# A change to a kernel

A Trainium2 kernel in raw Bass. Each change is traced through the code before it is run; then its result is given, and at the end why.

## The inputs

From the reference program:

~~~python
kernel_name = 'mk_adaln_ffn_d2_seqx_r4_0c89f5'
~~~

The reference program's inputs, by name, type and shape:

~~~text
x: float32 [4, 512, 512]
fside_BxSxS_0: float32 [4, 512, 512]
cond_512: float32 [4, 128]
L0_cond_w: float32 [512]
L0_cond_u: float32 [512]
L0_ffn_gate_w: float32 [8, 512]
L0_ffn_router_bias: float32 [8]
L0_ffn_W1: float32 [8, 512, 352]
L0_ffn_W3: float32 [8, 512, 352]
L0_ffn_W2: float32 [8, 352, 512]
L0_ffn_sw1: float32 [704, 512]
L0_ffn_sw3: float32 [704, 512]
L0_ffn_sw2: float32 [512, 704]
L1_cond_w: float32 [512]
L1_cond_u: float32 [512]
L1_ffn_gate_w: float32 [14, 512]
L1_ffn_cls_w: float32 [14, 512]
L1_ffn_extra_scale: float32 [14]
L1_ffn_extra_bias: float32 [14]
L1_ffn_wg: float32 [14, 352, 512]
L1_ffn_wu: float32 [14, 352, 512]
L1_ffn_wd: float32 [14, 512, 352]
L1_ffn_sg: float32 [704, 512]
L1_ffn_su: float32 [704, 512]
L1_ffn_sd: float32 [512, 704]
~~~

## The kernel

This version passes the check below. Parts that the changes do not touch are left out, as marked.

~~~python
from contextlib import ExitStack
import math
import numpy as np
import concourse.bass as bass
from concourse import mybir
P = 128
B, T, D = 4, 512, 512
N = B * T
NT = N // P
C = D // P
F = 352
FC = -(-F // P)
EXPERTS = (8, 14)
K = 2
SLOTS = tuple(N * K // P + e for e in EXPERTS)
UP = C * 2 * F
WC = UP + FC * D
PIECES = ((0, UP // 2), (UP // 2, UP), (UP, WC))
NP, UPP = len(PIECES), 2
UP_PIECES, DOWN_PIECES = range(UPP), range(UPP, NP)
EM, SM = max(EXPERTS), max(SLOTS)
LAYERS = len(EXPERTS)
NW = LAYERS * B * C
AHEAD_X = 4
SLOT_UNITS = (NT * 2 + EXPERTS[0] - 4) // 4
SLOT_ROUNDS = SLOT_UNITS // 2
LATE = (3, 2, 2)
assert NW // 2 + SLOT_UNITS + sum(LATE) == NW and SLOT_UNITS % 2
E30 = float(np.float32(np.exp(np.float32(30.0))))
BITS = 2.0 ** 23
CURVE = 1.0 / math.log(2.0) * 2.0 ** (1.0 - 1.0 / math.log(2.0))
SEED_SCALE = -math.log(2.0) / BITS
SEED_BIAS = 127.0 * math.log(2.0) - 0.5 * math.log(CURVE)
T_LO, T_HI = CURVE ** -0.5, CURVE ** 0.5
T_MID, T_HALF = (T_LO + T_HI) / 2, (T_HI - T_LO) / 2
CUBIC = np.polynomial.Chebyshev([0, 0, 0, 0, 1], domain=[T_LO, T_HI]).convert(kind=np.polynomial.Polynomial, domain=[-1, 1]).coef
CUBIC = -CUBIC[1:] / CUBIC[0]
FACTOR = -float(CUBIC[3])
ROOTS = np.polynomial.polynomial.polyroots(CUBIC)
REAL_ROOT = float(max(ROOTS, key=lambda r: r.real).real)
PAIR = min(ROOTS, key=lambda r: r.real)
CENTRE, RISE = float(PAIR.real), float(PAIR.imag) ** 2
POINTS, STEPS = 21, ((1,), (2, 3), (4, 5), (6,), (7, 8))
def unit_at(l, b, q):
    count = C if l == 0 else (*LATE, 0)[b]
    first = b * C + C if l == 0 else NW - sum(LATE[b:])
    if b == B - 1 or not 0 <= q < POINTS:
        return None, None
    stride = POINTS // count
    return (first + q // stride, q % stride) if q // stride < count and q % stride < len(STEPS) else (None, None)
def build(nc, x, kt, cond, wdec, ub, gates, bias, scale1, wts, out):
    f32, i32, f32r = mybir.dt.float32, mybir.dt.int32, mybir.dt.float32r
    ALU, ACT, AX = mybir.AluOpType, mybir.ActivationFunctionType, mybir.AxisListType
    ds = bass.ds
    ctx = ExitStack()
    with ctx:
        def sb(name, shape, dt=f32):
            return ctx.enter_context(nc.sbuf_tensor(name, shape, dt))
        def ps(name):
            return ctx.enter_context(nc.psum_tensor(name, [P, 512], f32))
        def sem(name):
            return ctx.enter_context(nc.semaphore(name))
        base_d = nc.dram_tensor("base_d", [N + P, D], f32, kind="Internal").ap()
        x1_d = nc.dram_tensor("x1_d", [N + P, D], f32, kind="Internal").ap()
# ... lines 65 to 71 left out
        before = sb("before", [P, P])
# ... lines 73 to 92 left out
        wl = sb("wl", [P, LAYERS, C])
        ul = sb("ul", [P, NW])
        dec = sb("dec", [P, LAYERS, B, C])
        osc = sb("osc", [P, LAYERS, B, C])
# ... lines 97 to 121 left out
        def in_slot(l):
            n = SLOTS[l]
            return flat_ratio[:, K * NT * P:K * NT * (P + 2 * n)].rearrange("p (k a s) -> p k a s", k=K * NT, a=2)
# ... lines 125 to 127 left out
        CHANGED, ORD, UPCODE, DOWNCODE, OTHER, BUF = range(6)
# ... lines 129 to 134 left out
        XT, GT, Y, LG = ps("XT"), ps("GT"), ps("Y"), ps("LG")
        params_in = sem("params_in")
        wkv_p_in = sem("wkv_p_in")
        xacc_in = [sem(f"xacc_in{t}") for t in range(NT)]
        consts = sem("consts")
        spare_zero = sem("spare_zero")
        dw_in = [sem(f"dw_in{p}") for p in range(NP)]
# ... lines 142 to 178 left out
        U = [0, 2 * NT + SLOTS[0]]
        X = [0, 2 * NT + SLOTS[0]]
        V = [0, NT + SLOTS[0]]
        W = [0, 3 * NP]
        def static_buffer(m):
            return WC if m // NP % 3 == 1 else 0
        PARTS = {0: (("fin", 1),), 1: (("x", 0),), 2: (("fin", 2),), 3: (("x", 1),), 4: (("fin", 3),),
                 5: (("x", 2),), 7: (("fin", 4), ("x", 3))}
        LAST = {0: (("fin", 1), ("fin", 2), ("fin", 3))}
        AHEAD = 5
        def parts(b, k):
            table = LAST if b == B - 1 else PARTS
            before_k = sum(len(table.get(i, ())) for i in range(k))
            return [(kind, j, b * 8 + (AHEAD + before_k + n)) for n, (kind, j) in enumerate(table.get(k, ()))]
        block = ctx.enter_context(nc.Block())
        @block.sync
        def _(sp):
            def load_w(l, e, p, loaded):
                lo, hi = PIECES[p]
                sp.dma_start(raw[:, lo:hi], wts[l][ds(e, 1), :, lo:hi].rearrange("e p n -> (e p) n")).then_inc(loaded[p], 16)
            def load_x(l, t):
                sp.dma_start(xacc[:, t, :], (x, x1_d)[l][t * P:(t + 1) * P, :]).then_inc(xacc_in[t], 16)
            def store_base(l, t, q):
                sp.wait_ge(xT_sb, q + (2 * NT * l + 1))
                sp.dma_start(base_d[t * P:(t + 1) * P, :], btok[t % 2][:, :]).then_inc(base_out[t % 2], 16)
            def store_acc(l, t):
                sp.wait_ge(y_added, NT * l + t + 2)
                sp.dma_start(acc_d[l][t * P:(t + 1) * P, :], xacc[:, t, :]).then_inc(acc_out, 16)
            def load_ahead(l, s, pieces):
                changed = sp.value_load(tab[0:1, CHANGED, ds(s, 1)])
                with sp.If(changed > 0):
                    o = sp.value_load(tab[0:1, ORD, ds(s, 1)], min_val=0, max_val=EM - 1)
                    e = sp.value_load(chosen[0:1, ds(o + 2, 1)], min_val=0, max_val=EXPERTS[l] - 1)
                    for p in pieces:
                        sp.wait_ge(ex_lo[l], o * NP + (p + 2))
                        load_w(l, e, p, ex_in[l])
            for l in range(LAYERS):
                E, NS = EXPERTS[l], SLOTS[l]
# ... lines 217 to 242 left out
                if l == 0:
                    sp.wait_ge(consts, 1)
                    for d in (base_d, *acc_d):
                        sp.dma_start(d[N:N + P, :], zrow[:, :]).then_inc(spare_zero, 16)
# ... lines 247 to 265 left out
                with sp.Fori(0, NS - 1) as s:
                    load_ahead(l, s, DOWN_PIECES)
                    load_ahead(l, s + 1, UP_PIECES)
                load_ahead(l, NS - 1, DOWN_PIECES)
            sp.wait_ge(y_out, 16 * (SLOTS[0] + SLOTS[1]))
            sp.wait_ge(acc_out, 16 * NT * LAYERS)
            sp.wait_ge(spare_zero, 48)
        @block.gpsimd
        def _(pool):
            for n in range(2):
                pool.dma_start(kb[n][:, :], kt[n, :, :]).then_inc(k_in[n], 16)
            nc.gpsimd.memset(zrow[:, :], 0.0).then_inc(consts, 1)
            nc.gpsimd.memset(ones[:, :], 1.0).then_inc(consts, 1)
            nc.gpsimd.memset(ident[:, :], 0.0).then_inc(consts, 1)
            pool.wait_ge(consts, 3)
            nc.gpsimd.affine_select(out=ident[:, :], in_=ident[:, :], compare_op=ALU.not_equal, fill=1.0, base=0,
                                    pattern=[[-1, P]], channel_multiplier=1).then_inc(consts, 1)
            nc.gpsimd.affine_select(out=before[:, :], in_=ones[:, :], compare_op=ALU.is_gt, fill=0.0, base=0,
                                    pattern=[[1, P]], channel_multiplier=-1).then_inc(consts, 1)
            def iota(dst, pattern, base=0, by_row=0):
                nc.gpsimd.iota(dst, pattern, base=base, channel_multiplier=by_row,
                               allow_small_or_imprecise_dtypes=True).then_inc(consts, 1)
            iota(iota_e[:, :], [[1, EM]])
            iota(rows_j[:, :], [[P, NT]])
# ... lines 290 to 294 left out
            def clamp(n, par):
                pool.wait_ge(exp_k, n + 1)
                pool.sem_inc(pool_on, 1)
                nc.gpsimd.tensor_scalar(ek[par][:, :], ek[par][:, :], E30, None, ALU.min).then_inc(min_k, 1)
                pool.wait_ge(exp_u, n + 1)
                pool.sem_inc(pool_on, 1)
                nc.gpsimd.tensor_scalar(euk[par][:, :], euk[par][:, :], E30, None, ALU.min).then_inc(min_u, 1)
            def products(n, par, load=True):
                pool.wait_ge(min_k, n + 1)
                if not (isinstance(n, int) and n == 0):
                    pool.wait_ge(wkv, n)
                pool.wait_ge(scaled, n + 1)
                nc.gpsimd.tensor_tensor(ekv[:, :], ek[par][:, :], kb[par][:, :], ALU.mult).then_inc(kv, 1)
                pool.wait_ge(min_u, n + 1)
                nc.gpsimd.tensor_tensor(eukv[:, :], euk[par][:, :], kb[par][:, :], ALU.mult).then_inc(ukv, 1)
                if load:
                    pool.wait_ge(ukv, n + 1)
                    pool.wait_ge(kv, n + 1)
                    pool.dma_start(kb[par][:, :], kt[ds(n + 2, 1), :, :].rearrange("n p t -> (n p) t")).then_inc(k_in[par], 16)
            def add_den(n, par):
                pool.wait_ge(min_u, n + 1)
                pool.wait_ge(den_sum, n + 1)
                nc.gpsimd.tensor_tensor(rec[:, :], rec[:, :], euk[par][:, :], ALU.add).then_inc(den, 1)
            def add_num(n):
                pool.wait_ge(num_sum, n + 1)
                pool.wait_ge(ukv, n + 1)
                nc.gpsimd.tensor_tensor(fwd[:, :], fwd[:, :], eukv[:, :], ALU.add).then_inc(num, 1)
            def seed_num(n):
                pool.wait_ge(num, n + 1)
                pool.wait_ge(seeded, n + 1)
                nc.gpsimd.tensor_tensor(fwd[:, :], fwd[:, :], seed[:, :], ALU.mult).then_inc(seeded_num, 1)
            def gather(l, s):
# ... lines 327 to 334 left out
                if l == 0 and s == 0:
                    pool.wait_ge(spare_zero, 48)
                nc.gpsimd.indirect_dma_start(xs[s % AHEAD_X], None, base_d[:, :],
                                             bass.IndirectOffsetOnAxis(ap=slot_i[:, s:s + 1], axis=0)).then_inc(xs_in[s % AHEAD_X], 16)
            def add_rows(l, s):
                pool.wait_ge(y_copied, l * SLOTS[0] + s + 1)
                if s == 0:
                    pool.wait_ge(acc_out, 16 * NT * (l + 1))
                if l or s:
                    pool.wait_ge(y_out, 16 * (l * SLOTS[0] + s))
                nc.gpsimd.indirect_dma_start(acc_d[l][:, :], bass.IndirectOffsetOnAxis(ap=slot_i[:, s:s + 1], axis=0),
                                             yb[s % 2][:, :], None, compute_op=ALU.add).then_inc(y_out, 16)
            clamp(0, 0)
            for n in range(NW // 2):
                products(n, n % 2)
                add_den(n, n % 2)
                add_num(n)
                seed_num(n)
                clamp(n + 1, (n + 1) % 2)
            for l in range(LAYERS):
                NS = SLOTS[l]
                for s in range(AHEAD_X):
                    gather(l, s)
                for s in range(NS):
                    if s + AHEAD_X < NS:
                        gather(l, s + AHEAD_X)
                    if s:
                        add_rows(l, s - 1)
                    n, k = NW // 2 + (s - 2) // 4, (s - 2) % 4
                    if l == 0 and 2 <= s < 2 + 4 * SLOT_UNITS:
                        if k == 0:
                            products(n, n % 2, load=n + 2 < NW)
                        elif k == 1:
                            add_den(n, n % 2)
                        elif k == 2:
                            add_num(n)
                            seed_num(n)
                        elif k == 3:
                            clamp(n + 1, (n + 1) % 2)
                add_rows(l, NS - 1)
                if l == 0:
                    for n in range(NW - sum(LATE), NW):
                        products(n, n % 2, load=n + 2 < NW)
                        add_den(n, n % 2)
                        add_num(n)
                        seed_num(n)
                        if n + 1 < NW:
                            clamp(n + 1, (n + 1) % 2)
            o = pool.value_load(tab[0:1, ORD, NS - 1:NS], min_val=0, max_val=EM - 1)
            for p in range(NP):
                pool.wait_ge(ex_in[LAYERS - 1][p], o * 16 + 32)
                pool.sem_inc(raw_landed, 1)
        flat_osc = osc[:, :, :, :].rearrange("p l b c -> p (l b c)")
        @block.scalar
        def _(act):
            def exps(n, par):
                act.wait_ge(k_in[par], 16 * (n // 2 + 1) if isinstance(n, int) else n * 8 + (16 - 8 * par))
                if not (isinstance(n, int) and n < 2):
                    act.wait_ge(wkv, n - 1)
                nc.scalar.activation(ek[par][:, :], kb[par][:, :], ACT.Exp).then_inc(exp_k, 1)
                nc.scalar.activation(euk[par][:, :], kb[par][:, :], ACT.Exp, bias=ul[:, ds(n, 1)]).then_inc(exp_u, 1)
                if isinstance(n, int) and n == 0:
                    act.wait_ge(consts, 1)
                    act.wait_ge(osc_known, 1)
                nc.scalar.activation(kb[par][:, :], kb[par][:, :], ACT.Copy, scale=flat_osc[:, ds(n, 1)]).then_inc(scaled, 1)
            def make_seed(n):
                act.wait_ge(den_ok, n + 1)
                nc.scalar.activation(seed[:, :], rec[:, :].bitcast(i32), ACT.Exp, bias=seed_bias[:, :], scale=SEED_SCALE).then_inc(seeded, 1)
            def square(n):
                act.wait_ge(t_known, n + 1)
                nc.scalar.activation(bwd[:, 0:T], rec[:, :], ACT.Square, bias=centre[:, :]).then_inc(squared, 1)
            def wkv_point(l, b, q):
                n, step = unit_at(l, b, q)
                if step == 2:
                    make_seed(n)
                    if n + 1 < NW:
                        exps(n + 1, (n + 1) % 2)
                if step == 3:
                    square(n)
            def part(l, kind, t, j, q):
                if kind == "x":
                    act.wait_ge(xT_ps, q + (X[l] + 1))
                    if t >= 4:
                        act.wait_ge(x_lo, t + (V[l] - 3))
                    nc.scalar.activation(bT[j], XT[:, :], ACT.Tanh, scale=0.5).then_inc(xT_sb, 1)
                else:
                    act.wait_ge(xT_ps, q + (X[l] + 1))
                    par = j % 2
                    if t >= 2:
                        act.wait_ge(base_out[par], 16 * (l * NT // 2 + t // 2))
                    elif l:
                        act.wait_ge(y_out, 16 * SLOTS[0])
                    elif t == 1:
                        act.wait_ge(spare_zero, 48)
                    nc.scalar.activation(btok[par][:, :], XT[:, :], ACT.Copy).then_inc(xT_sb, 1)
            def split_tile(l, t, j):
                act.wait_ge(bT_sb, t + (NT * l + 1))
                if t >= 2:
                    act.wait_ge(h3_ps, t * 2 + (U[l] - 1))
                elif l:
                    act.wait_ge(h3_ps, U[l])
                nc.scalar.activation(xTh[j % 2][:, :], bT[j % 4], ACT.Copy).then_inc(x_hi, 1)
            def silu(u, par):
                act.wait_ge(h1_ps, u + 1)
                nc.scalar.activation(g[par][:, 0:F], h1[par][:, 0:F], ACT.Silu).then_inc(silu_sb, 1)
            def split_g(u):
                act.wait_ge(gT_ps, u + 1)
                nc.scalar.activation(gTh[:, :], GT[:, 0:FC * P], ACT.Copy).then_inc(gT_hi, 1)
            def split_slot(l, s, par):
                act.wait_ge(xT_ps, s + (X[l] + 2 * NT + 1))
                if isinstance(s, int) and s == 0:
                    act.wait_ge(h3_ps, U[l] + 2 * NT - 2)
                else:
                    act.wait_ge(h3_ps, s + (U[l] + 2 * NT - 1))
                nc.scalar.activation(xTh[par][:, :], XT[:, :], ACT.Copy).then_inc(x_hi, 1)
            def copy_y(l, s, par, first=False):
                act.wait_ge(unit_done, U[l] + 2 * NT + s + 1)
                if first:
                    act.wait_ge(base_out[par], 16 * (NT // 2) * (l + 1))
                    act.wait_ge(slots_known, l + 1)
                else:
                    act.wait_ge(y_out, 16 * l * SLOTS[0] + 16 * (s - 1))
                nc.scalar.activation(yb[par][:, :], Y[:, :], ACT.Copy, scale=slot_w[:, ds(s, 1)]).then_inc(y_copied, 1)
            def static_hi(m):
                p, (lo, hi), at = m % NP, PIECES[m % NP], static_buffer(m)
                act.wait_ge(dw_in[p], 16 * (m // NP + 1))
                nc.scalar.activation(w_hi[:, at + lo:at + hi], raw[:, lo:hi], ACT.Copy).then_inc(dw_hi, 1)
            def changed(s):
                return act.value_load(tab[0:1, CHANGED, ds(s, 1)])
            def split_w(l, s, pieces, is_changed):
                with act.If(is_changed > 0):
                    o = act.value_load(tab[0:1, ORD, ds(s, 1)], min_val=0, max_val=EM - 1)
                    at = act.value_load(tab[0:1, OTHER, ds(s, 1)], min_val=0, max_val=WC)
                    for p in pieces:
                        lo, hi = PIECES[p]
                        act.wait_ge(ex_in[l][p], o * 16 + 16)
                        act.sem_inc(act_on, 1)
                        nc.scalar.activation(w_hi[:, ds(at + lo, hi - lo)], raw[:, lo:hi], ACT.Copy).then_inc(ex_hi[l], 1)
            act.wait_ge(wkv_p_in, 48)
            nc.scalar.activation(wl[:, :, :], wl[:, :, :], ACT.Exp).then_inc(astep, 1)
            act.wait_ge(astep, 1)
            nc.scalar.activation(wl[:, :, :], wl[:, :, :], ACT.Exp, scale=-1.0).then_inc(astep, 1)
            act.wait_ge(step, 1)
            nc.scalar.activation(tf[:, :], tf[:, :], ACT.Tanh, scale=0.5).then_inc(astep, 1)
            for n in range(2):
                exps(n, n)
            make_seed(0)
            square(0)
            for l in range(LAYERS):
                NS = SLOTS[l]
                if l:
                    act.wait_ge(unit_done, U[l])
                    for m in range(NP):
                        static_hi(W[l] + m)
                    for t in range(4):
                        part(l, "x", t, t, t)
                else:
                    for m in range(NP):
                        static_hi(m)
                    exps(2, 0)
                    make_seed(1)
                    square(1)
                    for t in range(2):
                        part(l, "x", t, t, t)
                    for m in range(NP, 2 * NP - 1):
                        static_hi(m)
                    exps(3, 1)
                    make_seed(2)
                    square(2)
                    for t in range(2, 4):
                        part(l, "x", t, t, t)
                    static_hi(2 * NP - 1)
                    exps(4, 0)
                    make_seed(3)
                    square(3)
                split_tile(l, 0, 0)
                part(l, "fin", 0, 0, 4)
                silu(U[l], 0)
                if l:
                    for m in range(NP, 2 * NP):
                        static_hi(W[l] + m)
                def batch(b):
                    for k in range(8):
                        u = b * 8 + (U[l] + k)
                        last = b == B - 1
                        todo = parts(b, k)
                        if k == 7 and not last:
                            split_tile(l, b * 4 + 4, 4)
                        split_g(u)
                        wkv_point(l, b, 3 * k - 1)
                        if k in (0, 2, 4):
                            split_tile(l, b * 4 + (1 + k // 2), 1 + k // 2)
                        if k == 7 and not last:
                            kind, j, q = todo[0]
                            part(l, kind, b * 4 + 4, j, q)
                        if not (last and k == 7):
                            silu(u + 1, (k + 1) % 2)
                        wkv_point(l, b, 3 * k)
                        for kind, j, q in (todo[1:] if k == 7 else todo):
                            part(l, kind, b * 4 + (j if kind == "fin" else 4 + j), j, q)
                        wkv_point(l, b, 3 * k + 1)
                        if last and k == 0:
                            route(l)
                def route(l):
                    n = NT * EXPERTS[l]
                    act.wait_ge(rt_dve, 3 * l + 1)
                    if l == 0:
                        nc.scalar.activation(rB[:, 0:n], rA[:, 0:n], ACT.Tanh, scale=0.5).then_inc(rt_act, 1)
                    else:
                        nc.scalar.activation(rB[:, 0:n].rearrange("p (t e) -> p t e", t=NT),
                                             rA[:, 0:2 * n].rearrange("p (t e) -> p t e", t=NT)[:, :, EM:], ACT.Tanh, scale=0.5).then_inc(rt_act, 1)
                        act.wait_ge(rt_dve, 6)
                        nc.scalar.activation(rB[:, 0:n], rB[:, 0:n], ACT.Exp).then_inc(rt_act, 1)
                for b in range(B):
                    batch(b)
                act.wait_ge(unit_done, U[l] + 2 * NT - 1)
                for m in range(2 * NP, 3 * NP):
                    static_hi(W[l] + m)
                for s in range(2):
                    split_slot(l, s, s)
                u0 = U[l] + 2 * NT
                silu(u0, 0)
                def slot(s, par, up=True, ahead=True, first=False, seeds=None, squares=None):
                    here = changed(s)
                    if up:
                        next_one = changed(s + 1)
                    split_g(s + u0)
                    split_w(l, s, DOWN_PIECES, here)
                    if up:
                        silu(s + (u0 + 1), 1 - par)
                    if seeds is not None:
                        n, at = seeds
                        make_seed(n)
                        exps(n + 1, 1 - at)
                    if squares is not None:
                        square(squares)
                    if up:
                        split_w(l, s + 1, UP_PIECES[:1], next_one)
                    if ahead:
                        split_slot(l, s + 2, par)
                    if up:
                        split_w(l, s + 1, UP_PIECES[1:], next_one)
                    copy_y(l, s, par, first)
                split_w(l, 0, UP_PIECES, changed(0))
                for s in range(2):
                    slot(s, s, first=True)
                if l == 0:
                    with act.Fori(0, SLOT_ROUNDS) as i:
                        for k in range(8):
                            n = i * 2 + (NW // 2 + k // 4)
                            slot(i * 8 + (2 + k), k % 2, seeds=(n, k // 4) if k % 4 == 2 else None, squares=n if k % 4 == 3 else None)
                    for k in range(4):
                        n = NW // 2 + SLOT_UNITS - 1
                        slot(2 + 8 * SLOT_ROUNDS + k, k % 2, seeds=(n, 0) if k == 2 else None, squares=n if k == 3 else None)
                    done = 2 + 4 * SLOT_UNITS
                else:
                    done = 2
                if l:
                    with act.Fori(done // 2, NS // 2 - 1) as i:
                        for k in range(2):
                            slot(i * 2 + k, k)
                slot(NS - 2, 0, ahead=False)
                slot(NS - 1, 1, up=False, ahead=False)
        @block.vector
        def _(dve):
            done = {"n": 0}
            def link(ins):
                done["n"] += 1
                ins.then_inc(step, 1)
                dve.wait_ge(step, done["at"] + done["n"])
            done["at"] = 0
            def enter(i, per_round):
                done["base"], done["outer"], done["n"] = done["n"], done["at"], 0
                done["at"] = i * per_round + done["base"]
            def leave(rounds, per_round):
                assert done["n"] == per_round, done["n"]
                done["at"], done["n"] = done["outer"], done["base"] + rounds * per_round
            flat_dec = dec[:, :, :, :].rearrange("p l b c -> p (l b c)")
            WKV_LINKS = 3
            def wkv_part(n, par, q, part):
                dec_n = flat_dec[:, ds(n, 1)]
                if part in (1, 3):
                    src = ek[par] if part == 1 else ekv
                    if part == 1:
                        if not (isinstance(n, int) and n == 0):
                            dve.wait_ge(wkv, n)
                        dve.wait_ge(min_k, n + 1)
                    else:
                        dve.wait_ge(den_sum, n + 1)
                        dve.wait_ge(kv, n + 1)
                    nc.vector.tensor_tensor_scan(fwd[:, :], dec_n.to_broadcast([P, T]), src[:, :], 0.0, ALU.mult, ALU.add)
                    link(nc.vector.tensor_tensor_scan(bwd[:, 0:T][:, ::-1], dec_n.to_broadcast([P, T]),
                                                      src[:, ::-1], 0.0, ALU.mult, ALU.add))
                elif part == 2:
                    nc.vector.scalar_tensor_tensor(rec[:, :], bwd[:, 1:T + 1], dec_n, fwd[:, :], ALU.mult, ALU.add).then_inc(den_sum, 1)
                elif part == 4:
                    nc.vector.scalar_tensor_tensor(fwd[:, :], bwd[:, 1:T + 1], dec_n, fwd[:, :], ALU.mult, ALU.add).then_inc(num_sum, 1)
                elif part == 5:
                    dve.wait_ge(den, n + 1)
                    nc.vector.tensor_scalar(rec[:, :], rec[:, :], 1e-8, None, ALU.max).then_inc(den_ok, 1)
                elif part == 6:
                    dve.wait_ge(seeded, n + 1)
                    nc.vector.tensor_tensor(rec[:, :], rec[:, :], seed[:, :], ALU.mult).then_inc(t_known, 1)
                elif part == 7:
                    dve.wait_ge(t_known, n + 1)
                    dve.wait_ge(seeded_num, n + 1)
                    link(nc.vector.scalar_tensor_tensor(fwd[:, :], rec[:, :], REAL_ROOT, fwd[:, :], ALU.subtract, ALU.mult))
                else:
                    dve.wait_ge(squared, n + 1)
                    nc.vector.scalar_tensor_tensor(flat_ratio[:, ds(q * T, T)], bwd[:, 0:T], RISE, fwd[:, :],
                                                   ALU.add, ALU.mult).then_inc(wkv, 1)
            def finish(l, t, b, j):
                dve.wait_ge(xT_sb, use_x(t, b, j) + (2 * NT * l + 1))
                if l == 0:
                    dve.wait_ge(wkv, b * C + C)
                else:
                    dve.wait_ge(wkv, NW // 2 + b * C + C)
                nc.vector.scalar_tensor_tensor(bT[j].rearrange("p (c t) -> p c t", c=C), bT[j].rearrange("p (c t) -> p c t", c=C), 1.0,
                                               ratio[:, ds(b, 1), :, j * P:(j + 1) * P].rearrange("p a c t -> p (a c) t"),
                                               ALU.add, ALU.mult).then_inc(bT_sb, 1)
            def use_x(t, b, j):
                if t < 4:
                    return t
                return (b - 1) * 8 + (AHEAD + (1, 3, 5, 7)[j])
            def split_tile(l, t, j):
                dve.wait_ge(x_hi, t + (V[l] + 1))
                nc.vector.tensor_tensor(xTl[j % 2][:, :], bT[j % 4], xTh[j % 2][:, :].bitcast(f32), ALU.subtract).then_inc(x_lo, 1)
            def split_slot(l, s, par):
                dve.wait_ge(x_hi, s + (V[l] + NT + 1))
                nc.vector.tensor_tensor(xTl[par][:, :], XT[:, :], xTh[par][:, :].bitcast(f32), ALU.subtract).then_inc(x_lo, 1)
            def split_g(u):
                dve.wait_ge(gT_hi, u + 1)
                nc.vector.tensor_tensor(gTl[:, :], GT[:, 0:FC * P], gTh[:, :].bitcast(f32), ALU.subtract).then_inc(gT_lo, 1)
            def static_lo(m):
                p, (lo, hi), at = m % NP, PIECES[m % NP], static_buffer(m)
                dve.wait_ge(dw_hi, m + 1)
                nc.vector.tensor_tensor(w_lo[:, at + lo:at + hi], raw[:, lo:hi],
                                        w_hi[:, at + lo:at + hi].bitcast(f32), ALU.subtract).then_inc(dw_lo, 1)
            def changed(s):
                return dve.value_load(tab[0:1, CHANGED, ds(s, 1)])
            def split_w(l, s, pieces, is_changed):
                with dve.If(is_changed > 0):
                    o = dve.value_load(tab[0:1, ORD, ds(s, 1)], min_val=0, max_val=EM - 1)
                    at = dve.value_load(tab[0:1, OTHER, ds(s, 1)], min_val=0, max_val=WC)
                    for p in pieces:
                        lo, hi = PIECES[p]
                        dve.wait_ge(ex_hi[l], o * NP + (p + 1))
                        nc.vector.tensor_tensor(w_lo[:, ds(at + lo, hi - lo)], raw[:, lo:hi],
                                                w_hi[:, ds(at + lo, hi - lo)].bitcast(f32), ALU.subtract).then_inc(ex_lo[l], 1)
            def gate(u, par):
                dve.wait_ge(silu_sb, u + 1)
                dve.wait_ge(h3_ps, u + 1)
                nc.vector.tensor_tensor(g[par][:, 0:F], g[par][:, 0:F], h3[par][:, 0:F], ALU.mult).then_inc(g_sb, 1)
            def add_shared(l, t):
                dve.wait_ge(unit_done, U[l] + 2 * t + 2)
                dve.wait_ge(xacc_in[t], 16 * (l + 1))
                nc.vector.tensor_tensor(xacc[:, t, :], xacc[:, t, :], Y[:, :], ALU.add).then_inc(y_added, 1)
# ... lines 692 to 694 left out
            def route_scores(l):
                E = EXPERTS[l]
# ... lines 697 to 704 left out
                else:
# ... lines 706 to 718 left out
                    link(nc.vector.tensor_tensor(c3, b3, row(1, scaleb), ALU.mult))
                    link(nc.vector.tensor_scalar(rB[:, 0:n], rC[:, 0:n], 1.0, None, ALU.add))
            def route_choose(l, j):
                a3, b3, c3 = v3(l, rA), v3(l, rB), v3(l, rC)
# ... lines 723 to 734 left out
                if l == 0 and j + 1 == K:
                    link(nc.vector.tensor_tensor(m16[0][:, :], wsel[0], wsel[1], ALU.add))
                    link(nc.vector.tensor_scalar(m16[0][:, :], m16[0][:, :], 1e-12, None, ALU.max))
                    link(nc.vector.reciprocal(m16[1][:, :], m16[0][:, :]))
                    nc.vector.tensor_tensor(wsel[0], wsel[0], m16[1][:, :], ALU.mult)
# ... lines 740 to 742 left out
            def place_tables(l):
                E, NS = EXPERTS[l], SLOTS[l]
# ... lines 745 to 755 left out
                link(nc.vector.tensor_tensor_scan(ends[:, 0:E], ones[:, 0:E], ntiles[:, 0:E], 0.0, ALU.mult, ALU.add))
                link(nc.vector.tensor_scalar(counts[:, 0:E], ntiles[:, 0:E], 1.0, None, ALU.min))
                link(nc.vector.tensor_tensor_scan(filled[:, 0:E], ones[:, 0:E], counts[:, 0:E], 0.0, ALU.mult, ALU.add))
                NO = EM + 2
                ro = rD[:, 0:NO * E].rearrange("p (s e) -> p s e", s=NO)
                link(nc.vector.tensor_tensor(ro, by_slot(NO), over(filled, NO), ALU.is_gt))
                link(nc.vector.tensor_reduce(rB[:, 0:NO], ro, AX.X, ALU.add))
                nc.vector.tensor_scalar(chosen[:, :], rB[:, 0:NO], float(E - 1), None, ALU.min)
                rs = rD[:, 0:NS * E].rearrange("p (s e) -> p s e", s=NS)
                link(nc.vector.tensor_tensor(rs, by_slot(NS), over(ends, NS), ALU.is_gt))
                link(nc.vector.tensor_tensor(rs, rs, over(counts, NS), ALU.mult))
                link(nc.vector.tensor_reduce(rB[:, 0:NS], rs, AX.X, ALU.add))
                link(nc.vector.tensor_scalar(filled[:, E - 1:E], filled[:, E - 1:E], -1.0, None, ALU.add))
                order, changed = tabf[:, ORD, 0:NS], tabf[:, CHANGED, 0:NS]
                link(nc.vector.tensor_scalar(order, rB[:, 0:NS], filled[:, E - 1:E], None, ALU.min))
                nc.vector.memset(tabf[:, CHANGED, 0:1], 0.0)
                link(nc.vector.tensor_tensor(tabf[:, CHANGED, 1:NS], tabf[:, ORD, 1:NS], tabf[:, ORD, 0:NS - 1], ALU.subtract))
                link(nc.vector.tensor_scalar(rB[:, 0:NS], changed, -2.0, 1.0, ALU.mult, ALU.add))
                link(nc.vector.tensor_tensor_scan(tabf[:, BUF, 0:NS], rB[:, 0:NS], changed, 0.0, ALU.mult, ALU.add))
                nc.vector.tensor_scalar(tabf[:, OTHER, 0:NS], tabf[:, BUF, 0:NS], -float(WC), float(WC), ALU.mult, ALU.add)
                link(nc.vector.tensor_scalar(rB[:, 0:NS], iota_s[:, 0:NS], ends[:, E - 1:E], None, ALU.is_le))
                link(nc.vector.tensor_scalar(tabf[:, DOWNCODE, 0:NS], order, float(NP), 1.0, ALU.mult, ALU.add))
                link(nc.vector.tensor_scalar(tabf[:, UPCODE, 0:NS], tabf[:, DOWNCODE, 0:NS], float(UPP - NP), 1.0, ALU.add, ALU.max))
# ... lines 779 to 784 left out
            def place_tokens(l):
                E = EXPERTS[l]
# ... lines 787 to 796 left out
                link(nc.vector.tensor_copy(pos_i[:, :], pos2[:, :]))
                link(nc.vector.tensor_scalar(pos_i[:, :], pos_i[:, :], 7, None, ALU.logical_shift_right))
                link(nc.vector.tensor_copy(slot_s[:, :], pos_i[:, :]))
                link(nc.vector.scalar_tensor_tensor(row_q[:, :], slot_s[:, :], -float(P), pos2[:, :], ALU.mult, ALU.add))
            def each(a, n):
                return a[:, :].rearrange("p (k a) -> p k a", a=1).to_broadcast([P, K * NT, n])
            def mark_rows(l):
                link(nc.vector.tensor_tensor(in_row, iota_q[:, :].rearrange("p (a q) -> p a q", a=1).to_broadcast([P, K * NT, P]),
                                             each(row_q, P), ALU.is_equal))
            def mark_slots(l):
                NS = SLOTS[l]
                by_token, by_weight = in_slot(l)[:, :, 0, :], in_slot(l)[:, :, 1, :]
                link(nc.vector.scalar_tensor_tensor(by_token, iota_s[:, 0:NS].rearrange("p (a s) -> p a s", a=1).to_broadcast([P, K * NT, NS]),
                                                    -1.0, each(slot_s, NS), ALU.add, ALU.is_equal))
                link(nc.vector.tensor_tensor(by_weight, by_token, each(wsel2, NS), ALU.mult))
                nc.vector.tensor_tensor(by_token, by_token, each(token1[:, :, :].rearrange("p k t -> p (k t)"), NS),
                                        ALU.mult).then_inc(rt_dve, 1)
            def know_slots(l):
                NS = SLOTS[l]
                dve.wait_ge(rt_pe, 2 * l + 2)
                spare, token = slot_f[:, 0, 0:NS], slot_f[:, 1, 0:NS]
                nc.vector.tensor_copy(slot_w[:, 0:NS], LG[:, NS:2 * NS])
                nc.vector.tensor_scalar(spare, LG[:, 0:NS], 0.0, None, ALU.is_equal)
                link(nc.vector.tensor_scalar(token, LG[:, 0:NS], -1.0, None, ALU.add))
                link(nc.vector.scalar_tensor_tensor(token, spare, spare1[:, :], token, ALU.mult, ALU.add))
                nc.vector.tensor_copy(slot_i[:, 0:NS], token).then_inc(slots_known, 1)
# ... lines 823 to 842 left out
            for c in range(C):
# ... lines 844 to 847 left out
                if c == 0:
                    dve.wait_ge(consts, 12)
                    nc.vector.tensor_scalar(seg[:, :, :], seg[:, :, :], 1.0, None, ALU.min)
            for l in range(LAYERS):
                NS = SLOTS[l]
# ... lines 853 to 863 left out
                def wkv_point(b, q):
                    n, step = unit_at(l, b, q)
                    for part in () if n is None else STEPS[step]:
                        wkv_part(n, n % 2, n - l * NW // 2, part)
                def batch(b):
                    last = b == B - 1
# ... lines 870 to 904 left out
                for m in range(2 * NP, 3 * NP):
                    static_lo(W[l] + m)
                u0 = U[l] + 2 * NT
                for s in range(2):
                    split_slot(l, s, s)
                gate(u0, 0)
                def slot(s, par, n=None, q=None, first=False, mid=(), end=()):
                    here, next_one = changed(s), changed(s + 1)
                    split_g(s + u0)
                    split_w(l, s, DOWN_PIECES, here)
                    for part in mid:
                        wkv_part(n, first, q, part)
                    gate(s + (u0 + 1), 1 - par)
                    split_w(l, s + 1, UP_PIECES[:1], next_one)
                    if not (isinstance(s, int) and s + 2 >= NS):
                        split_slot(l, s + 2, par)
                    split_w(l, s + 1, UP_PIECES[1:], next_one)
                    for part in end:
                        wkv_part(n, first, q, part)
                split_w(l, 0, UP_PIECES, changed(0))
                for s in range(2):
                    slot(s, s)
                if l == 0:
                    quarter = (dict(mid=(1,), end=(2,)), dict(mid=(3,), end=(4,)), dict(mid=(5,), end=(6,)), dict(end=(7, 8)))
                    per = 2 * WKV_LINKS
                    with dve.Fori(0, SLOT_ROUNDS) as i:
                        enter(i, per)
                        for k in range(8):
                            slot(i * 8 + (2 + k), k % 2, i * 2 + (NW // 2 + k // 4), i * 2 + k // 4, k // 4, **quarter[k % 4])
                    leave(SLOT_ROUNDS, per)
                    for k in range(4):
                        n = NW // 2 + SLOT_UNITS - 1
                        slot(2 + 8 * SLOT_ROUNDS + k, k % 2, n, n - NW // 2, 0, **quarter[k])
                else:
                    rounds = NS // 2 - 2
                    with dve.Fori(0, rounds) as i:
                        enter(i, 0)
                        for k in range(2):
                            slot(i * 2 + (2 + k), k)
                    leave(rounds, 0)
                slot(NS - 2, 0)
                split_g(NS - 1 + u0)
                split_w(l, NS - 1, DOWN_PIECES, changed(NS - 1))
        @block.tensor
        def _(pe):
            def part(l, kind, t, j, q):
                if q == 0:
                    if l:
                        pe.wait_ge(x_lo, V[l])
                else:
                    pe.wait_ge(xT_sb, q + 2 * NT * l)
                if kind == "x":
                    pe.wait_ge(xacc_in[t], 16 * (l + 1))
                    src = xacc[:, t, :]
                else:
                    n = EXPERTS[0] if l == 0 else 2 * EXPERTS[1]
                    pe.wait_ge(bT_sb, t + (NT * l + 1))
                    src = bT[j % 4]
                    for c in range(C):
                        last = nc.tensor.matmul(LG[:, ds(t * n, n)], src[:, c * P:(c + 1) * P], gw[l][:, c, :], start=(c == 0), stop=(c == C - 1))
                    last.then_inc(logits, 1)
                for c in range(C):
                    last = nc.tensor.transpose(XT[:, c * P:(c + 1) * P], src[:, c * P:(c + 1) * P], ident[:, :])
                last.then_inc(xT_ps, 1)
            def up(par, xpar, buf):
                for ps_, off, s in ((h1, 0, h1_ps), (h3, F, h3_ps)):
                    for c in range(C):
                        at = buf * WC + c * 2 * F + off
                        hi, lo = (a[xpar][:, c * P:(c + 1) * P] for a in (xTh, xTl))
                        nc.tensor.matmul(ps_[par][:, 0:F], hi, w_hi[:, at:at + F], start=(c == 0), stop=False)
                        nc.tensor.matmul(ps_[par][:, 0:F], hi, w_lo[:, at:at + F], start=False, stop=False)
                        last = nc.tensor.matmul(ps_[par][:, 0:F], lo, w_hi[:, at:at + F], start=False, stop=(c == C - 1))
                    last.then_inc(s, 1)
            def transpose_g(u, par):
                pe.wait_ge(g_sb, u + 1)
                for j in range(FC):
                    last = nc.tensor.transpose(GT[:, j * P:(j + 1) * P], g[par][:, j * P:(j + 1) * P], ident[:, :])
                last.then_inc(gT_ps, 1)
            def down(u, buf, first, last_of):
                at = lambda j: buf * WC + UP + j * D
                for j in range(FC):
                    hi = gTh[:, j * P:(j + 1) * P]
                    nc.tensor.matmul(Y[:, :], hi, w_hi[:, at(j):at(j) + D], start=(first and j == 0), stop=False)
                    nc.tensor.matmul(Y[:, :], hi, w_lo[:, at(j):at(j) + D], start=False, stop=False)
                pe.wait_ge(gT_lo, u + 1)
                for j in range(FC):
                    last = nc.tensor.matmul(Y[:, :], gTl[:, j * P:(j + 1) * P], w_hi[:, at(j):at(j) + D],
                                            start=False, stop=(last_of and j == FC - 1))
                last.then_inc(unit_done, 1)
            def transpose_slot(l, s, at):
                pe.wait_ge(xs_in[at], (s - at) * (16 // AHEAD_X) + (16 + 16 * (l * SLOTS[0] // AHEAD_X)))
                if isinstance(s, int) and s == 0:
                    pe.wait_ge(xT_sb, 2 * NT * (l + 1))
                else:
                    pe.wait_ge(x_lo, s + (V[l] + NT))
                for c in range(C):
                    last = nc.tensor.transpose(XT[:, c * P:(c + 1) * P], xs[at][:, c * P:(c + 1) * P], ident[:, :])
                last.then_inc(xT_ps, 1)
            pe.wait_ge(consts, 12)
            pe.wait_ge(params_in, 80)
            for l in range(LAYERS):
                NS = SLOTS[l]
# ... lines 1007 to 1011 left out
                def weights(n):
                    pe.wait_ge(dw_lo, W[l] + n)
                def shared_up(u, k, t):
                    if k % 2 == 0:
                        pe.wait_ge(x_lo, t + (V[l] + 1))
                    up(k % 2, k // 2 % 2, k % 2)
                def batch(b):
                    last = b == B - 1
                    for k in range(8):
                        u = b * 8 + (U[l] + k)
                        todo = parts(b, k)
                        if last and k == 7:
                            pe.wait_ge(rt_dve, 3 if l == 0 else 8)
                            NS = SLOTS[l]
# ... lines 1026 to 1055 left out
                for s in range(2):
                    transpose_slot(l, s, s)
                u0 = U[l] + 2 * NT
                def load(row, s):
                    return pe.value_load(tab[0:1, row, ds(s, 1)])
                def slot_up(s, par, code):
                    pe.wait_ge(x_lo, s + (V[l] + NT + 1))
                    pe.sem_inc(pe_on, 1)
                    with pe.If(code > BUF1):
                        pe.wait_ge(ex_lo[l], code & (BUF1 - 1))
                        pe.sem_inc(pe_on, 1)
                        up(par, par, 1)
                    with pe.Else():
                        with pe.If(code > 0):
                            pe.wait_ge(ex_lo[l], code & (BUF1 - 1))
                            pe.sem_inc(pe_on, 1)
                            up(par, par, 0)
                        with pe.Else():
                            pe.sem_inc(h1_ps, 1)
                            pe.sem_inc(h3_ps, 1)
                def slot(s, k, ahead=True, first=False):
                    par = k % 2
                    code = load(DOWNCODE, s)
                    if ahead:
                        ahead_code = load(UPCODE, s + 2)
                        transpose_slot(l, s + 2, (k + 2) % AHEAD_X)
                    if first:
                        pe.wait_ge(y_added, NT * (l + 1) + 1)
                    else:
                        pe.wait_ge(y_copied, s + SLOTS[0] * l)
                    pe.wait_ge(gT_hi, s + (u0 + 1))
                    with pe.If(code > BUF1):
                        pe.wait_ge(ex_lo[l], code & (BUF1 - 1))
                        pe.sem_inc(pe_on, 1)
                        down(s + u0, 1, True, True)
                    with pe.Else():
                        with pe.If(code > 0):
                            pe.wait_ge(ex_lo[l], code & (BUF1 - 1))
                            pe.sem_inc(pe_on, 1)
                            down(s + u0, 0, True, True)
                        with pe.Else():
                            pe.wait_ge(gT_lo, s + (u0 + 1))
                            pe.sem_inc(unit_done, 1)
                    if not (isinstance(s, int) and s == NS - 1):
                        transpose_g(s + (u0 + 1), 1 - par)
                    if ahead:
                        slot_up(s + 2, par, ahead_code)
                pe.wait_ge(routed, l + 1)
                pe.wait_ge(dw_lo, W[l] + 3 * NP)
                for s in range(2):
                    if s:
                        transpose_g(u0, 0)
                    slot_up(s, s, load(UPCODE, s))
                slot(0, 0, first=True)
                slot(1, 1)
                rounds = (NS - 4) // AHEAD_X
                with pe.Fori(0, rounds) as i:
                    for k in range(2, 2 + AHEAD_X):
                        slot(i * AHEAD_X + k, k)
                for s in range(2 + rounds * AHEAD_X, NS):
                    slot(s, s, ahead=s + 2 < NS)
def pack_experts(up, gate, down):
    e = up.shape[0]
    both = np.concatenate([gate, up], axis=2).reshape(e, C, P, 2 * F).transpose(0, 2, 1, 3).reshape(e, P, UP)
    padded = np.zeros((e, FC * P, D), np.float32)
    padded[:, :F] = down
    low = padded.reshape(e, FC, P, D).transpose(0, 2, 1, 3).reshape(e, P, FC * D)
    return np.ascontiguousarray(np.concatenate([both, low], axis=2))
def kernel(x, fside_BxSxS_0, cond_512, L0_cond_w, L0_cond_u, L0_ffn_gate_w, L0_ffn_router_bias, L0_ffn_W1,
# ... lines 1125 to 1131 left out
    rep = lambda v, n: np.ascontiguousarray(np.broadcast_to(np.tile(a(v), n), (P, n * a(v).size)))
# ... lines 1133 to 1156 left out
    ap = {n: nc.dram_tensor(f"in_{n}", v.shape, mybir.dt.float32, kind="ExternalInput").ap() for n, v in ins.items()}
    out = nc.dram_tensor("out_x", (N + P, D), mybir.dt.float32, kind="ExternalOutput").ap()
# ... lines 1159 to 1163 left out
~~~

## The check

Each version is built for the chip and then run in the instruction-level simulator with its race detector on. The run must end, and the outputs must be finite and agree with the reference within bounds. A version can fail by a data race, a semaphore race, a deadlock, NaN or inf, wrong values, a read of memory that it has not written, or a refusal by the build. The simulator fills memory that was never written with NaN and refuses most reads of bytes that still belong to an earlier tile.

## Change 1, to the kernel above

~~~diff
--- before.py
+++ after.py
@@ -393,8 +393,8 @@
                     act.wait_ge(wkv, n - 1)
                 nc.scalar.activation(ek[par][:, :], kb[par][:, :], ACT.Exp).then_inc(exp_k, 1)
                 nc.scalar.activation(euk[par][:, :], kb[par][:, :], ACT.Exp, bias=ul[:, ds(n, 1)]).then_inc(exp_u, 1)
+            def scale_v(n, par):
                 if isinstance(n, int) and n == 0:
-                    act.wait_ge(consts, 1)
                     act.wait_ge(osc_known, 1)
                 nc.scalar.activation(kb[par][:, :], kb[par][:, :], ACT.Copy, scale=flat_osc[:, ds(n, 1)]).then_inc(scaled, 1)
             def make_seed(n):
@@ -411,6 +411,8 @@
                         exps(n + 1, (n + 1) % 2)
                 if step == 3:
                     square(n)
+                    if n + 1 < NW and n + 1 != C:
+                        scale_v(n + 1, (n + 1) % 2)
             def part(l, kind, t, j, q):
                 if kind == "x":
                     act.wait_ge(xT_ps, q + (X[l] + 1))
@@ -478,6 +480,7 @@
             nc.scalar.activation(tf[:, :], tf[:, :], ACT.Tanh, scale=0.5).then_inc(astep, 1)
             for n in range(2):
                 exps(n, n)
+                scale_v(n, n)
             make_seed(0)
             square(0)
             for l in range(LAYERS):
@@ -492,6 +495,7 @@
                     for m in range(NP):
                         static_hi(m)
                     exps(2, 0)
+                    scale_v(2, 0)
                     make_seed(1)
                     square(1)
                     for t in range(2):
@@ -499,12 +503,14 @@
                     for m in range(NP, 2 * NP - 1):
                         static_hi(m)
                     exps(3, 1)
+                    scale_v(3, 1)
                     make_seed(2)
                     square(2)
                     for t in range(2, 4):
                         part(l, "x", t, t, t)
                     static_hi(2 * NP - 1)
                     exps(4, 0)
+                    scale_v(4, 0)
                     make_seed(3)
                     square(3)
                 split_tile(l, 0, 0)
@@ -560,14 +566,16 @@
                         next_one = changed(s + 1)
                     split_g(s + u0)
                     split_w(l, s, DOWN_PIECES, here)
-                    if up:
-                        silu(s + (u0 + 1), 1 - par)
                     if seeds is not None:
                         n, at = seeds
                         make_seed(n)
                         exps(n + 1, 1 - at)
+                    if up:
+                        silu(s + (u0 + 1), 1 - par)
                     if squares is not None:
-                        square(squares)
+                        n, at = squares
+                        square(n)
+                        scale_v(n + 1, 1 - at)
                     if up:
                         split_w(l, s + 1, UP_PIECES[:1], next_one)
                     if ahead:
@@ -582,10 +590,10 @@
                     with act.Fori(0, SLOT_ROUNDS) as i:
                         for k in range(8):
                             n = i * 2 + (NW // 2 + k // 4)
-                            slot(i * 8 + (2 + k), k % 2, seeds=(n, k // 4) if k % 4 == 2 else None, squares=n if k % 4 == 3 else None)
+                            slot(i * 8 + (2 + k), k % 2, seeds=(n, k // 4) if k % 4 == 2 else None, squares=(n, k // 4) if k % 4 == 3 else None)
                     for k in range(4):
                         n = NW // 2 + SLOT_UNITS - 1
-                        slot(2 + 8 * SLOT_ROUNDS + k, k % 2, seeds=(n, 0) if k == 2 else None, squares=n if k == 3 else None)
+                        slot(2 + 8 * SLOT_ROUNDS + k, k % 2, seeds=(n, 0) if k == 2 else None, squares=(n, 0) if k == 3 else None)
                     done = 2 + 4 * SLOT_UNITS
                 else:
                     done = 2
~~~

### Trace

1. The diff, hunk by hunk.
 - `exps` loses its last `ACT.Copy` on `kb[par]`, which becomes `scale_v(n, par)` and increments `scaled`. `act.wait_ge(consts, 1)` disappears; `osc_known` stays for n = 0.
 - `wkv_point` calls `scale_v(n + 1, ...)` after `square(n)`, guarded by `n + 1 < NW and n + 1 != C`.
 - The startup and the three prologue `exps` calls of layer 0 each get a `scale_v` directly behind them.
 - In `slot`, `silu` moves behind `make_seed`/`exps`; `squares` becomes a pair, and `scale_v(n + 1, 1 - at)` follows `square(n)`.
 - The loop and tail calls pass `(n, k // 4)` or `(n, 0)`.

2. Is every unit scaled once and in order? NW = 2·4·4 = 32.
 - Startup gives 0, 1; the layer 0 prologue gives 2, 3, 4.
 - In layer 0 batches, `unit_at` has count 4, first = 4b + 4 and stride 21 // 4 = 5. Step 3 falls at q = 3, 8, 13, 18, all below 21. For b = 0..2, n = 4..15, so `scale_v` covers 5..16. The value n + 1 = 4 never arises, so the guard drops nothing.
 - SLOT_UNITS = (32 + 8 - 4) // 4 = 9 and SLOT_ROUNDS = 4. The loop has n = 16 + 2i + k // 4, from 16 to 23, and the tail has n = 24: `scale_v` covers 17..25.
 - In layer 1, LATE = (3, 2, 2) puts first at 25, 28 and 30. Strides are 7, 10, 10, with step 3 at q = 3, 10, 17 or 3, 13. n = 25..31, so `scale_v` covers 26..31, and n = 31 is stopped by `n + 1 < NW`.
 The sequence is 0..31 with `scaled` ending at 32, and no step 3 comes without its step 2 before it, since the ACT points run q = -1, 0, 1, 2, ... up to 22 in order.

3. Buffer parity in the slots. `exps(n + 1, 1 - at)` and `scale_v(n + 1, 1 - at)` use the same `at`. For i = 0, k = 2: n = 16, at = 0, exps(17, 1); k = 3: scale_v(17, 1). For i = 3, k = 7: n = 23, at = 1, scale_v(24, 0). Tail: n = 24, scale_v(25, 1). Each equals (n + 1) % 2. `ds(n, 1)` on `flat_osc` takes a loop expression exactly as the old line in `exps` did, and reaches at most column 31 of 32.

4. Can `kb[par]` be changed or replaced between `exps(n+1)` and the later `scale_v(n+1)`? The next writer is the DMA in `products(n+1)`, which comes behind `pool.wait_ge(scaled, n + 1)` for its own unit plus `ukv` and `kv`. So the load for unit n + 3 cannot start before `scale_v(n+1)` has completed. The `k_in[par]` wait is in `exps(n+1)`, earlier on the same engine, and covers the write too. Both `Exp` reads precede the in-place write on the ACT queue; it is write after read, the same pair that `exps` already holds in the kernel above, which passes.
 Does anyone read unscaled values? `ekv` and `eukv` both follow the `scaled` wait in `products`. `clamp` touches only `ek` and `euk`. Nothing else printed reads `kb`.

5. The removed `consts` wait. Threshold 1 is met by the first memset of Pool, `zrow`. It gives no cover to `ones`, `ident` or anything later. Does a printed ACT instruction read `zrow`? None does; the SP engine stores it behind its own `wait_ge(consts, 1)`. The scaling reads `kb` (k_in) and `flat_osc` (osc_known, kept). `seed_bias` and `centre` are written in lines that are left out, but they could never have rested on value 1 unless they came with the first memset. `make_seed(0)` also waits for `den_ok`, which follows DVE part 5, which waits `den`, which Pool raises in `add_den(0)` after its whole constant section. That covers everything Pool writes there. The question closes on `act.wait_ge(den_ok, n + 1)` as far as Pool's constants go.

6. Deadlock in the batches. For unit n, ACT at step 3 does `square(n)` then `scale_v(n + 1)`. `square(n)` needs `t_known` n + 1, which is part 6 of DVE and needs `seeded` n + 1, made at step 2. Does part 6 of n need `scaled` n + 2? Before it come parts 1 to 5 of n; part 3 needs `kv` n + 1, thus `scaled` n + 1, done after `square(n - 1)`. Pool order is products(n), add_den, add_num, seed_num, clamp(n + 1), products(n + 1); only the last needs `scaled` n + 2, and parts 7 and 8 of n need only `seeded_num` and `squared`. So the delay never closes a loop. Example n = 5: scale_v(5) at q = 3 of b = 0, and DVE part 3 of unit 5 comes at q = 6.
 At the layer 1 border, `scale_v(25)` was done in slot k = 3 of the tail, before Pool's `products(25)` after the slots; `scale_v(26)` needs only `square(25)`, part 6 at b = 0, q = 3.

7. Does the moved `silu` close a cycle? Take i = 0, k = 2: s = 4, n = 16. ACT now runs split_g(4), split_w DOWN, make_seed(16), exps(17), then silu of slot 5.
 - `make_seed(16)` needs `den_ok` 17: DVE part 5, `mid` of slot 4. DVE does split_g, split_w DOWN, part 5, and only then `gate(s + (u0 + 1), ...)`, the instruction that waits for `silu_sb`. So part 5 stands before the need of silu.
 - Part 5 needs `den` 17: Pool `add_den(16)` in iteration s = 3, behind `add_rows(2)`, whose `y_copied` came in ACT slot 2. `den_sum` comes from part 2 at the end of DVE slot 2. Neither needs slot 5's silu. The gather in that iteration is partly left out.
 - `exps(17)` needs `wkv` 16, done at unit 15 in the batches, and `k_in[1]`, issued by `products(15)`.
 Middle trip, k = 6 with i = 1: s = 16, n = 19. `exps(20)` needs `wkv` 19, part 8 of unit 18, ended in DVE slot 13, which ACT passed before slot 16. Tail k = 2: s = 36, n = 24, same shape. With s = 36 and NS = 16 + ... = 32·4/8 + 8 = 2048·2/128 + 8 = 40, `up` still applies and slot 37 exists.

8. Races from the later silu. Could PE overwrite `h1[1 - par]` before the read? The next `up` into that bank is `slot_up(s + 3)`, behind `transpose_g(s + 1)`, which waits `g_sb`, which follows `silu_sb`. Does silu overwrite `g[1 - par]` too soon? Its old readers are the transposes of unit s - 1; `split_g(s)` on ACT waits `gT_ps` one unit later, still ahead. `h1`, `h3`, `XT`, `GT`, `Y`, `LG` are separate tensors, and the shifted instructions `make_seed` and `exps` touch only SBUF. The interior of `slot_up` is partly cut elsewhere, but its order against `transpose_g` is printed.

9. Shared scratch. `seed` is rewritten by make_seed(n) only after `den_ok` n + 1, and part 5(n) follows parts 6 and 7 of n - 1, the latter behind `seeded_num`. `square(n)` writes `bwd` after `t_known`, behind part 4. Neither order changed. `ek`/`euk` reuse still stands behind `wkv`.

10. Weighing. The count, the parity, the lifetime of `kb[par]` and both reorderings close. The riskiest new access is the delayed in-place `ACT.Copy` on `kb[par]`, closed by `pool.wait_ge(scaled, n + 1)`; the riskiest new wait order is `make_seed` before `silu`, closed by `mid=(5,)` standing before `gate`. The remaining doubt is an unseen use of `consts` 1. The forecast is that the version passes.

Verdict before the run: it passes the check (chance of passing: 94 in 100).

### Result

The version passed the check. It also gave the right result on a Trainium2 chip.

## Why change 1 passed

A near version deadlocked:

~~~text
DeadlockException: Deadlock detected!
simulate(): machine quiescent with 13 timeline(s) still parked — deadlock:
  Core 0: DVE waits for ACT, ACT waits for DVE.
  The program has branches, so an instruction said to be still to come may never run.
  Core 0: DVE is stuck at I-17059 (FusedRegOps, just before kernel.py:690): ex_hi0 (Sem131) is 8 and must be >= 9. ACT I-3199 (Activation, kernel.py:474) adds 1 on each pass of its loop, and ACT is stuck in that loop at I-4177; 39 more instructions would add to it.
[cut]
~~~

From that version to this one:

~~~diff
--- before.py
+++ after.py
@@ -566,9 +566,9 @@
                         next_one = changed(s + 1)
                     split_g(s + u0)
+                    split_w(l, s, DOWN_PIECES, here)
                     if seeds is not None:
                         n, at = seeds
                         make_seed(n)
                         exps(n + 1, 1 - at)
-                    split_w(l, s, DOWN_PIECES, here)
                     if up:
                         silu(s + (u0 + 1), 1 - par)
~~~

The easiest place to break was the order inside ACT's `slot` when `make_seed(n)` moves forward. `make_seed(n)` waits for `den_ok`, which DVE raises in part 5. DVE reaches part 5 (`mid`) only after `split_w(l, s, DOWN_PIECES, here)`, whose `dve.wait_ge(ex_hi[l], o * NP + (p + 1))` needs ACT's own `split_w` of the same slot. This version keeps that ACT line ahead of `make_seed(n)`. It moves the seed only ahead of `silu`, and DVE asks for that in `gate`, after part 5.

The near version put `make_seed` and `exps` ahead of `split_w(l, s, DOWN_PIECES, here)`. Its message fits: `ex_hi0` is 8 and must be at least 9. With NP = 3, 9 = 2·3 + 2 + 1, so o = 2 and p = 2, the only down piece. DVE thus stood in the down split, and ACT could not reach its own. The message does not name ACT's wait at I-4177; it is likely `den_ok` in `make_seed`. Slots whose expert does not change skip both splits, so the cycle needs a changed expert at a seed slot.

The rule comes from the code and the message: each engine's program order must offer what the other waits for first. The delayed `scale_v` is safe by `pool.wait_ge(scaled, n + 1)`.

The trace in hindsight. The forecast was right. Step 7 decided it: it lists the down split before the seed on ACT and before part 5 on DVE. But it tests `silu` against `gate` and never names the `ex_hi` wait that makes the first order necessary; step 10 repeats that gap.

Step 7, "32·4/8 + 8 = 2048·2/128 + 8 = 40": 32·4/8 + 8 is 24; only the second expression gives 40. Step 6, "parts 7 and 8 of n need only `seeded_num` and `squared`": part 7 also waits for `t_known`, which closes no loop. Step 8, "The interior of `slot_up` is partly cut elsewhere": `slot_up` is printed whole, which does not change the step's finding.

Step 5 on `seed_bias` and `centre`, and step 8 on `h1` and `h3` being separate tensors, rest on left-out lines. The passes settle the doubt about `consts` 1 for this program.

To carry over. When an ACT instruction that waits for DVE is moved within a slot, list each ACT product that DVE waits for before it raises that semaphore, conditional weight splits included, and check that ACT still issues them all earlier.
